# A change to a kernel

A Trainium2 kernel in raw Bass. Each change is traced through the code before it is run; then its result is given, and at the end why.

## The inputs

From the reference program:

~~~python
kernel_name = 'mk_xattn_seq_d2_seqx_r8_f318a0'
~~~

The reference program's inputs, by name, type and shape:

~~~text
x: float32 [64, 64, 128]
ctx_1024: float32 [64, 64, 128]
mask_BxS2_ik0: int32 [64, 64]
L0_xattn_w_qkv: float32 [128, 384]
L0_xattn_b_qkv: float32 [384]
L0_xattn_w_ckv: float32 [128, 256]
L0_xattn_b_ckv: float32 [256]
L0_xattn_g1: float32 [128]
L0_xattn_be1: float32 [128]
L0_xattn_g2: float32 [128]
L0_xattn_be2: float32 [128]
L0_xattn_gf: float32 [128]
L0_xattn_bf: float32 [128]
L0_xattn_w1: float32 [128, 512]
L0_xattn_b1: float32 [512]
L0_xattn_w2: float32 [512, 128]
L0_xattn_b2: float32 [128]
L1_xattn_ln_w: float32 [128]
L1_xattn_ln_b: float32 [128]
L1_xattn_wq: float32 [128, 128]
L1_xattn_bq: float32 [128]
L1_xattn_wk: float32 [128, 128]
L1_xattn_bk: float32 [128]
L1_xattn_wv: float32 [128, 128]
L1_xattn_bv: float32 [128]
L1_xattn_wo: float32 [128, 128]
L1_xattn_bo: float32 [128]
~~~

## The kernel

This version passes the check below. Parts that the changes do not touch are left out, as marked.

~~~python
from collections import namedtuple
from contextlib import ExitStack
import concourse.bass as bass
from concourse import mybir
ALU = mybir.AluOpType
ACT = mybir.ActivationFunctionType
AX_X = mybir.AxisListType.X
F32 = mybir.dt.float32
F16 = mybir.dt.float16
BF16 = mybir.dt.bfloat16
I32 = mybir.dt.int32
P = 128
B, T, D = 64, 64, 128
H, DH, F = 16, 8, 512
CB = 8
CHUNKS = B // CB
TOK = CB * T
TILES = TOK // P
FC = F // P
G = 4
HG = H // G
PARTS = 2
TERMS = 3
ROWS = TERMS * HG * DH
Q_PART = (0, 0, 1)
K_PART = (0, 1, 0)
PAIRS = H // 2
VW = 16
# ... lines 29 to 31 left out
CAUSAL = -1e30
N_VEC = 12 + FC
KEYMASK = 32768.0
FILL = 16 * TERMS * G
Body = namedtuple("Body", "reg base")
FIRST, LAST = -1, CHUNKS
SLOTS = 12
STARTS = ((FIRST, 8), (LAST, 4))
LAG = {"in": -1, "ffn": 0, "out": 1}
def after(i, n=1):
    return Body(i.reg, i.base + n)
def chunk(stage, i):
    return i.base - LAG[stage] + (0 if i.reg is None else i.reg)
def odd(stage, i):
    return (i.base - LAG[stage]) % 2
def runs(stage, i):
    return i.reg is not None or 0 <= i.base - LAG[stage] < CHUNKS
def unit_stage(t):
    return "ffn" if t < 5 else "out" if t < 9 else "in"
def layer(t):
    return 1 if 5 <= t < 9 else 0
def place(t):
    return t + 3 if t < 5 else t - 5 if t < 9 else t - 9
def ahead(i, t, n):
    b = i
    while n:
        t += 1
        if t == SLOTS:
            b, t = after(b), 0
        if b.base > LAST or (b.base == LAST and i.base < LAST):
            return None
        n -= runs(unit_stage(t), b)
    return b, t
def behind(i, t):
    while True:
        t -= 1
        if t < 0:
            i, t = after(i, -1), SLOTS - 1
        if runs(unit_stage(t), i) or (i.base, t) in STARTS:
            return i, t
JOB_LIST = [
    ("q1", 0, "a", "out", 1, "dve"),
    ("ctx_t", 1, "a", "in", 0, "act"), ("k_ctx", 1, "b", "in", 0, "dve"),
    ("x_t", 2, "a", "in", 0, "act"), ("k0", 2, "b", "in", 0, "dve"),
# ... lines 76 to 85 stand in the diff
READER = {name: who for name, _, _, _, _, who in JOB_LIST}
# ... lines 87 to 93 stand in the diff
POOLED = [("keep", "ffn"), ("mask_row", "ffn"), ("gain", "ffn"), ("offset", "ffn"), ("x1_b2", "ffn"),
# ... lines 95 to 105 stand in the diff
        t = name[1]
        return (runs(unit_stage(t), i) or (b, t) in STARTS) and ahead(i, t, 1) is not None
    return runs(stage, i)
def nth(events, i, name, who=None):
    names = [e[0] for e in events]
    def upto(b):
        whole = sum(happens(n, s, a) for a in range(FIRST, b) for n, s in events if who in (None, READER.get(n)))
        part = [e for e in events[:names.index(name) + 1] if who in (None, READER.get(e[0]))]
        return whole + sum(happens(n, s, b) for n, s in part if b >= FIRST)
    n = upto(i.base)
    if i.reg is None:
        return n
    period = len([e for e in events if who in (None, READER.get(e[0]))])
    assert n > 0 and upto(i.base + 1) - n == period
    return i.reg * period + n
def wait(engine, semaphore, value):
    if not isinstance(value, int) or value > 0:
        engine.wait_ge(semaphore, value)
# ... lines 124 to 129 left out
C_ID, C_HH = 0, P
CW = P + HG
C_IDB, C_EQ, C_HK, C_HQ = 0, P, 2 * P, 2 * P + T
CWB = C_HQ + 2 * T
C_S0 = 0
C_S1 = PAIRS * P
CWS = 2 * PAIRS * P
# ... lines 137 to 154 left out
def xattn_program(nc, io, consts, out):
    ctx = ExitStack()
    with ctx:
        def sb(name, shape, dt=F32):
            return ctx.enter_context(nc.sbuf_tensor(name, shape, dt))
        def two(name, shape, dt=F32):
            return [sb(f"{name}{n}", shape, dt) for n in (0, 1)]
        def sem(name):
            return ctx.enter_context(nc.semaphore(name))
        w_qkv = sb("w_qkv", [P, 3 * D])
        w_ckv = sb("w_ckv", [P, 2 * D])
        w1 = sb("w1", [P, F])
        w2 = sb("w2", [P, FC, D])
        w_t = sb("w_t", [P, 4, D])
        vectors = sb("vectors", [N_VEC, P])
        cols = sb("cols", [P, N_VEC])
        (G1, BE1, GF, BF, LW, LB, BQ0, BK0, BKC, BQ1, BK1, BV1) = range(12)
        B1 = 12
        row_g2 = sb("row_g2", [P, D])
        row_be2 = sb("row_be2", [P, D])
        row_b2 = sb("row_b2", [P, D])
        row_bv0 = sb("row_bv0", [P, D])
        row_bo = sb("row_bo", [P, D])
        half = sb("half", [P, TILES])
        cst = sb("cst", [P, CW + CWB])
        cstb = sb("cstb", [P, CWB], BF16)
        spread = sb("spread", [P, CWS], BF16)
        identity = cst[:, C_ID:C_ID + P]
        hh_mask = cst[:, C_HH:C_HH + HG]
# ... lines 184 to 191 left out
        normed_ft = sb("normed_ft", [P, TOK])
        ctx_t = two("ctx_t", [P, TOK])
        q_part = sb("q_part", [P, PARTS, TOK], F16)
        q_diag = sb("q_diag", [P, PARTS, CB, HG, T], F16)
        k_part = sb("k_part", [P, PARTS, CB, 2, T], F16)
        k1_part = sb("k1_part", [P, PARTS, TOK], F16)
        q_stack = two("q_stack", [P, G, CB, HG * T], F16)
        k_stack = two("k_stack", [P, G, CB, 2 * T], F16)
        q1_stack = sb("q1_stack", [P, G, CB, HG * T], F16)
        k1_stack = sb("k1_stack", [P, G, TOK], F16)
        v0 = two("v0", [P, CB, H, VW])
        v1 = sb("v1", [P, TILES, H, 2, VW])
        probs = two("probs", [P, H, T])
        top = sb("top", [P, 2, PAIRS])
        top_rep = two("top_rep", [P, TOPS], BF16)
        top_row = two("top_row", [P, P], BF16)
# ... lines 208 to 213 left out
        o_nat = sb("o_nat", [P, 2, D])
        x1 = two("x1", [P, TILES, D])
        x2 = two("x2", [P, TILES, D])
        hidden = sb("hidden", [P, FC, TOK])
        k1_full = sb("k1_full", [P, TOK])
# ... lines 219 to 225 stand in the diff
        bank = [ctx.enter_context(nc.psum_tensor(f"bank{n}", [P, 512], F32)) for n in range(8)]
# ... lines 227 to 232 stand in the diff
        s_cast = sem("s_cast")
# ... lines 234 to 239 stand in the diff
        s_job = sem("s_job")
        s_act_job = sem("s_act_job")
        s_dve_job = sem("s_dve_job")
        s_hi = sem("s_hi")
        s_diag = sem("s_diag")
        s_k1_lo = sem("s_k1_lo")
        s_kst = sem("s_kst")
        s_qst = sem("s_qst")
        s_k1st = sem("s_k1st")
        s_q1st = sem("s_q1st")
        s_pool = sem("s_pool")
        s_scores_q = sem("s_scores_q")
        s_top = sem("s_top")
        s_scores_k = sem("s_scores_k")
        s_probs = sem("s_probs")
        s_mixed = sem("s_mixed")
        s_o_t = sem("s_o_t")
        s_side = sem("s_side")
        s_side_read = sem("s_side_read")
        s_x1 = sem("s_x1")
        s_stored = sem("s_stored")
        s_step = sem("s_step")
        tokens = lambda a: a.rearrange("(c t b) q d -> c (b q) t d", c=CHUNKS, b=2)
        x_d, ctx_d, out_d = tokens(io["x"]), tokens(io["ctx_1024"]), tokens(out)
        mask_d = io["mask_BxS2_ik0"].rearrange("(c b) k -> c (b k)", c=CHUNKS)
        block = ctx.enter_context(nc.Block())
        def across(v):
            return v.partition_broadcast(P)
        col_of = [("L0_xattn_g1", 0), ("L0_xattn_be1", 0), ("L0_xattn_gf", 0), ("L0_xattn_bf", 0),
# ... lines 269 to 288 stand in the diff
            with engine.Fori(0, CHUNKS - 3, 2) as r:
                body(Body(r, 1))
                body(Body(r, 2))
            body(Body(None, CHUNKS - 1))
# ... lines 293 to 300 stand in the diff
            def body(i):
                diag = q_diag[:].rearrange("p a b h q -> p a b (h q)")
                if runs("in", i):
                    c = chunk("in", i)
                    wait(sp, s_x1, nth(RESIDUALS, after(i, -1), 5))
                    sp.dma_start(x_in[odd("in", i)][:], x_d[c]).then_inc(s_x, 16)
                    if i.base != FIRST:
# ... lines 308 to 330 stand in the diff
                    sp.dma_start(out_d[chunk("out", i)], result[:]).then_inc(s_stored, 16)
            pipeline(sp, body)
            sp.wait_ge(s_stored, 16 * CHUNKS)
        @block.gpsimd
        def _(pool):
            fills = [(half[:], -0.5), (v0[0][:], 0.0), (v0[1][:], 0.0), (top_row[0][:], 0.0), (top_row[1][:], 0.0),
                     (top_rep[0][:], 0.0), (top_rep[1][:], 0.0)]
# ... lines 338 to 361 stand in the diff
                    nc.gpsimd.tensor_tensor(normed_f[:], normed_f[:], rows(row_be2), ALU.add).then_inc(s_pool, 1)
                    root(i, "x1_again")
                    nc.gpsimd.tensor_tensor(x1[o][:], x1[o][:], rows(row_b2), ALU.add).then_inc(s_pool, 1)
# ... lines 365 to 374 stand in the diff
        def _(act):
            def job(i, name):
                wait(act, s_job, nth(JOBS, i, name))
                return dense_bank[BANK[name]]
            def exp(i, t):
                wait(act, s_scores_k, nth(UNITS, i, t))
# ... lines 381 to 385 left out
            def copy_mixed(i, t):
                wait(act, s_mixed, nth(UNITS, i, t))
                if t % 2:
                    wait(act, s_side, nth(SIDES, i, ("nat", t)))
                half_of = (t + 1) % 2
                if layer(t) == 0:
                    dst = o_t[:, :, half_of, :].rearrange("p (s a) q -> p a s q", s=2)
                    src = mixed[:, 0:256].rearrange("p (a s q) -> p a s q", a=2, s=2)
                else:
                    dst = o_t[:, :, half_of, :]
                    src = mixed[:, 0:256].rearrange("p (g q) -> p g q", g=G)
                nc.scalar.copy(dst, src).then_inc(s_o_t, 1)
            def mix(i, t):
                wait(act, s_side, nth(SIDES, i, ("back", t)))
                if i.base > 0:
                    wait(act, s_job, nth(JOBS, after(i, -1), "out"))
                at = 2 * P * BACK.index(t)
                nc.scalar.activation(
                    mix_t[:, at:at + 2 * P].rearrange("p (t s q) -> p s t q", t=2, s=2),
                    side[:, 0:2 * P].rearrange("p (s t q) -> p s t q", s=2, t=2), ACT.Identity,
                    bias=cols[:, BV1:BV1 + 1]).then_inc(s_side_read, 1)
            def high(i, name, dst, src, bias):
                nc.scalar.activation(dst, src, ACT.Identity, bias=cols[:, bias:bias + 1]).then_inc(s_hi, 1)
            def keys(name, i):
                return job(i, name)[:].rearrange("p (b k) -> p b k", k=T)
            def scaled(i, name, dst, gain, offset):
                nc.scalar.activation(dst[:], job(i, name)[:], ACT.Identity, scale=cols[:, gain:gain + 1],
                                     bias=cols[:, offset:offset + 1]).then_inc(s_act_job, 1)
            def dense(i, t, where):
                if (t, where) == (0, "a") and runs("out", i):
                    wait(act, s_diag, nth(DIAGS, after(i, -1), "q0"))
                    high(i, "q1", q_part[:, 0], job(i, "q1")[:], BQ1)
                if (t, where) == (1, "a") and runs("in", i):
                    nc.scalar.copy(ctx_t[odd("in", i)][:], job(i, "ctx_t")[:]).then_inc(s_act_job, 1)
                if (t, where) == (1, "b") and runs("in", i):
                    if i.base > FIRST:
                        wait(act, s_kst, FILL * chunk("in", i))
# ... lines 423 to 425 left out
                if (t, where) == (2, "b") and runs("in", i):
                    high(i, "k0", k_part[:, 0, :, 0, :], keys("k0", i), BK0)
                if (t, where) == (3, "a") and runs("in", i):
                    wait(act, s_diag, nth(DIAGS, i, "q1"))
# ... lines 430 to 447 stand in the diff
                        ins = nc.scalar.copy(v1[r, :, :, s, 0:DH], src[r])
                    ins.then_inc(s_act_job, 1)
                if (t, where) == (11, "b") and runs("ffn", i):
                    scaled(i, "x2_t", normed_ft, LW, LB)
            def body(i):
                for t in range(SLOTS):
                    unit = runs(unit_stage(t), i)
                    if unit:
                        exp(i, t)
                    if t in BACK and runs("out", i):
                        mix(i, t)
                    dense(i, t, "a")
# ... lines 460 to 481 stand in the diff
                    who = READER[other]
                    wait(pe, s_act_job if who == "act" else s_dve_job, nth(JOBS, before, other, who))
                return dense_bank[BANK[name]]
            def transposes(i, name, src):
# ... lines 486 to 489 left out
            def product(i, name, w, src):
                b = open_job(i, name)
                nc.tensor.matmul(b[:], w, src[:], start=True, stop=True).then_inc(s_job, 1)
# ... lines 493 to 498 left out
            def dense(i, t, where):
                o = odd("in", i)
                if (t, where) == (0, "a") and runs("out", i):
                    wait(pe, s_act_job, nth(JOBS, after(i, -1), "x2_t", "act"))
                    product(i, "q1", w_t[:, 0, :], normed_ft)
                if (t, where) == (1, "a") and runs("in", i):
                    pe.wait_ge(s_ctx, 16 * (chunk("in", i) + 1))
                    transposes(i, "ctx_t", ctx_in)
                if (t, where) == (1, "b") and runs("in", i):
                    wait(pe, s_act_job, nth(JOBS, i, "ctx_t", "act"))
# ... lines 509 to 512 left out
                if (t, where) == (2, "b") and runs("in", i):
                    wait(pe, s_act_job, nth(JOBS, i, "x_t", "act"))
# ... lines 515 to 517 left out
                if t in (4, 5) and where == "a" and runs("in", i):
                    name = ("v0a", "v0b")[t - 4]
                    b = open_job(i, name)
                    for n in range(4):
                        at = slice((4 * (t - 4) + n) * T, (4 * (t - 4) + n + 1) * T)
                        nc.tensor.matmul(b[0:T, n * D:(n + 1) * D], normed_t[:, at], w_qkv[:, 2 * D:3 * D],
                                         start=True, stop=True)
                        ins = nc.tensor.matmul(b[T:P, n * D:(n + 1) * D], ctx_t[o][:, at], w_ckv[:, D:2 * D],
                                               start=True, stop=True)
                    ins.then_inc(s_job, 1)
# ... lines 528 to 547 stand in the diff
                    transposes(i, "x2_t", normed_f)
                if (t, where) == (11, "c") and runs("out", i):
                    wait(pe, s_side_read, nth(SIDES, i, ("back", 10)))
                    by_tokens(i, "out", mix_t, w_t[:, 3, :])
            def by_query(i, t):
                c, b, o = chunk(unit_stage(t), i), place(t), odd(unit_stage(t), i)
# ... lines 554 to 561 stand in the diff
                            hide_key.unsqueeze(1).broadcast_to([P, 4, T]), start=True, stop=False,
                            skip_group_check=True)
                        for a in range(4):
                            g, half_of = 2 * n + a // 2, a % 2
# ... lines 566 to 570 left out
                    else:
                        s = 2 * b + n
                        for a in range(PAIRS):
                            ins = nc.tensor.matmul(
                                query_bank[n][:, a * T:(a + 1) * T],
# ... lines 576 to 582 stand in the diff
                    for m in (0, 1):
                        if layer(t) == 0:
                            nc.tensor.matmul(key_bank[n][:, 256 * m:256 * m + 256], k_stack[o][0:ROWS, 2 * n + m, b, :],
                                             q_stack[o][0:ROWS, 2 * n + m, b, :], start=(m == 0), stop=False,
# ... lines 587 to 595 left out
                wait(pe, s_side_read, nth(SIDES, j, ("top", slot)))
# ... lines 597 to 602 left out
            def top_to_rows(i, t, slot):
                wait(pe, s_top, nth(UNITS, i, t))
                wait(pe, s_side_read, nth(SIDES, slot[0], ("top", slot[1])) - 1)
                nc.tensor.transpose(side_rows, top_rep[t % 2][:], identity_b).then_inc(s_side, 1)
            def to_tokens(i, t):
                wait(pe, s_o_t, nth(UNITS, i, t) - 1 if runs(unit_stage(t), i) else nth(UNITS, i, t))
                wait(pe, s_side_read, nth(SIDES, i, ("nat", t)) - 1)
# ... lines 610 to 613 left out
            def to_features(i, t):
                wait(pe, s_side_read, nth(SIDES, i, ("back", t)) - 1)
# ... lines 616 to 618 left out
            def values(i, t):
                wait(pe, s_probs, nth(UNITS, i, t))
                wait(pe, s_o_t, nth(UNITS, i, t) - 1)
# ... lines 622 to 629 left out
                else:
                    for h in range(H):
                        j, g = h % 4, h // 4
                        ins = nc.tensor.matmul(
                            mixed[32 * j:32 * j + 32, T * g:T * g + T],
                            v1[:, b, h].rearrange("p s w -> p (s w)"), pr[:, h, :], start=True, stop=True)
                ins.then_inc(s_mixed, 1)
# ... lines 637 to 659 stand in the diff
            steps = [0]
            def step(ins):
# ... lines 662 to 673 stand in the diff
            def flat(a):
                return a[:].rearrange("p t d -> p (t d)")
            def norm_stats(i, name, src):
                for t in range(TILES):
                    ins = nc.vector.bn_stats(stat6[:, t, :], src[:, t, :])
# ... lines 679 to 684 left out
            def norm_rows(i, name, src, dst):
                wait(dve, s_rstd, nth(NORMS, i, name))
                for t in range(TILES):
                    ins = nc.vector.tensor_scalar(dst[:, t, :], src[:, t, :], mean_var[name][:, t, 0:1],
                                                  rstd[name][:, t:t + 1], ALU.subtract, ALU.mult)
                ins.then_inc(s_norm, 1)
            def low(i, name, src, bias, hi, lo):
# ... lines 692 to 714 stand in the diff
            def copy_rows(i, t, slot):
                wait(dve, s_side, nth(SIDES, slot[0], ("top", slot[1])))
                nc.vector.tensor_copy(top_row[t % 2][0:TOPS], side_rows).then_inc(s_side_read, 1)
            def normalize(i, t):
                wait(dve, s_side, nth(SIDES, i, ("nat", t)))
                if layer(t - 1) == 0:
# ... lines 721 to 725 left out
                    for s in (0, 1):
                        num = nat[:, s].rearrange("p (a w) -> p a w", w=32)[:, :, VW * s:VW * s + DH]
                        ins = nc.vector.tensor_tensor(
# ... lines 729 to 731 left out
                    wait(dve, s_side_read, nth(SIDES, i, ("nat", t)))
                    nc.vector.tensor_tensor(x1[o][:, tile, :], x_in[o][:, tile, :], o_nat[:, 0, :],
                                            ALU.add).then_inc(s_x1, 1)
                else:
# ... lines 736 to 738 left out
                    for s in (0, 1):
                        ins = nc.vector.tensor_tensor(
                            o_nat[:, s, :].rearrange("p (h d) -> p h d", d=DH), nat[:, :, s, 0:DH],
                            both[:, :, s].unsqueeze(2).broadcast_to([P, H, DH]), ALU.mult)
                    ins.then_inc(s_side_read, 1)
            def dense(i, t, where):
                o, f = odd("in", i), odd("ffn", i)
# ... lines 746 to 752 stand in the diff
                if (t, where) == (1, "b") and runs("in", i):
                    low(i, "k_ctx", job(i, "k_ctx")[:].rearrange("p (b k) -> p b k", k=T), BKC,
                        k_part[:, 0, :, 1, :], k_part[:, 1, :, 1, :])
                    if i.base > FIRST:
                        wait(dve, s_job, nth(JOBS, after(i, -1), "out"))
                    norm_rows(i, "x", x_in[o], normed)
                if (t, where) == (2, "b") and runs("in", i):
                    low(i, "k0", job(i, "k0")[:].rearrange("p (b k) -> p b k", k=T), BK0, k_part[:, 0, :, 0, :],
                        k_part[:, 1, :, 0, :])
                if (t, where) == (3, "a") and runs("in", i):
                    low(i, "q0", job(i, "q0")[:], BQ0, q_part[:, 0], q_part[:, 1])
                    if i.base > 0:
# ... lines 765 to 771 stand in the diff
                        v0[o][:, b:b + 4, :, 0:DH], job(i, name)[:].rearrange("p (b h d) -> p b h d", b=4, d=DH),
                        row_bv0[:].rearrange("p (h d) -> p h d", d=DH).unsqueeze(1).broadcast_to([P, 4, H, DH]),
                        ALU.add).then_inc(s_dve_job, 1)
# ... lines 775 to 777 left out
                if (t, where) == (5, "b") and runs("ffn", i):
                    if i.base > 0:
                        wait(dve, s_job, nth(JOBS, after(i, -1), "out"))
                    norm_rows(i, "x1", x1[f], normed_f)
                if (t, where) == (6, "b") and runs("ffn", i):
                    wait(dve, s_pool, nth(POOLED, i, "offset"))
# ... lines 784 to 801 stand in the diff
                    nc.vector.tensor_tensor(k1_part[:, 1], k1_full[:], k1_part[:, 0], ALU.subtract).then_inc(s_k1_lo, 1)
                if (t, where) == (11, "c") and runs("out", i):
                    wait(dve, s_pool, nth(POOLED, after(i, -1), "x2_bo"))
                    if i.base > 1 or i.reg is not None:
                        wait(dve, s_stored, 16 * chunk("out", i))
                    nc.vector.tensor_tensor(flat(result), job(i, "out")[:], flat(x2[odd("out", i)]),
                                            ALU.add).then_inc(s_dve_job, 1)
            def body(i):
# ... lines 810 to 829 stand in the diff
        "L0_xattn_b1", "L0_xattn_w2", "L0_xattn_b2", "L1_xattn_ln_w", "L1_xattn_ln_b", "L1_xattn_wq", "L1_xattn_bq",
        "L1_xattn_wk", "L1_xattn_bk", "L1_xattn_wv", "L1_xattn_bv", "L1_xattn_wo", "L1_xattn_bo"]
def kernel(**inputs):
# ... lines 833 to 837 left out
    arrays, io = {}, {}
    for name in _INS + ["constants"]:
        a = _np.ascontiguousarray(constants() if name == "constants" else inputs[name])
        arrays[f"in_{name}"] = a
        io[name] = nc.dram_tensor(f"in_{name}", a.shape, _mybir.dt.from_np(a.dtype), kind="ExternalInput").ap()
# ... lines 843 to 846 left out
~~~

## The check

Each version is built for the chip and then run in the instruction-level simulator with its race detector on. The run must end, and the outputs must be finite and agree with the reference within bounds. A version can fail by a data race, a semaphore race, a deadlock, NaN or inf, wrong values, a read of memory that it has not written, or a refusal by the build. The simulator fills memory that was never written with NaN and refuses most reads of bytes that still belong to an earlier tile.

## Change 1, to the kernel above

~~~diff
--- before.py
+++ after.py
@@ -76,10 +76,10 @@
     ("q0", 3, "a", "in", 0, "dve"),
     ("v0a", 4, "a", "in", 0, "dve"), ("v0b", 5, "a", "in", 0, "dve"),
     ("f_t", 7, "b", "ffn", 1, "act"),
-    ("w1_0", 8, "a", "ffn", 1, "act"), ("w1_1", 8, "b", "ffn", 1, "act"),
-    ("w1_2", 9, "a", "ffn", 1, "act"), ("w1_3", 9, "b", "ffn", 1, "act"),
-    ("w2", 10, "a", "ffn", 1, "dve"), ("k1", 10, "b", "ffn", 1, "dve"),
-    ("v1", 11, "a", "ffn", 1, "act"), ("x2_t", 11, "b", "ffn", 1, "act"),
+    ("w1_0", 8, "b", "ffn", 0, "act"), ("w1_1", 8, "b", "ffn", 1, "act"),
+    ("w1_2", 8, "b", "ffn", 0, "act"), ("w1_3", 8, "b", "ffn", 1, "act"),
+    ("w2", 9, "b", "ffn", 0, "dve"), ("k1", 10, "a", "ffn", 1, "dve"),
+    ("v1", 10, "b", "ffn", 0, "act"), ("x2_t", 11, "b", "ffn", 1, "act"),
     ("out", 11, "c", "out", 1, "dve")]
 JOBS = [(name, stage) for name, _, _, stage, _, _ in JOB_LIST]
 BANK = {name: bank for name, _, _, _, bank, _ in JOB_LIST}
@@ -87,7 +87,7 @@
 UNITS = [(t, unit_stage(t)) for t in range(SLOTS)]
 NORMS = [("x", "in"), ("x1", "ffn"), ("x1_again", "ffn"), ("x2", "ffn")]
 HIGHS = [("q1", "out"), ("k_ctx", "in"), ("k0", "in"), ("q0", "in"), ("k1", "ffn")]
-DIAGS = [("q1", "out"), ("q0", "in")]
+DIAGS = [("q1_hi", "out"), ("q1", "out"), ("q0_hi", "in"), ("q0", "in")]
 NAT = {1: "ffn", 3: "ffn", 5: "ffn", 7: "out", 9: "out", 11: "in"}
 BACK = (8, 10)
 RESIDUALS = [(t, NAT[t]) for t in (1, 3, 5, 11)]
@@ -95,11 +95,11 @@
           ("x2_bo", "ffn")]
 SIDES = []
 for _t in range(SLOTS):
-    SIDES.append((("top", _t), "top"))
     if _t in NAT:
         SIDES.append((("nat", _t), NAT[_t]))
     if _t in BACK:
         SIDES.append((("back", _t), "out"))
+    SIDES.append((("top", _t), "top"))
 def happens(name, stage, b):
     i = Body(None, b)
     if stage == "top":
@@ -219,7 +219,7 @@
         mix_t = sb("mix_t", [P, TOK])
         mask_in = sb("mask_in", [P, TOK], I32)
         keep = sb("keep", [P, TOK])
-        mask_row = sb("mask_row", [P, TOK], F16)
+        mask_row = two("mask_row", [P, TOK], F16)
         result = sb("result", [P, TILES, D])
         w_nat = k1_full
         spread_in = hidden
@@ -227,6 +227,9 @@
         query_bank, key_bank, dense_bank, side, mixed = bank[0:2], bank[2:4], bank[4:6], bank[6], bank[7]
         side_rows = side[0:TOPS, 0:P // 2].bitcast(BF16)
         s_const = sem("s_const")
+        s_late = sem("s_late")
+        s_cols = sem("s_cols")
+        s_cols_read = sem("s_cols_read")
         s_wt = sem("s_wt")
         s_wt_read = sem("s_wt_read")
         s_setup = sem("s_setup")
@@ -234,6 +237,7 @@
         s_x = sem("s_x")
         s_ctx = sem("s_ctx")
         s_mask = sem("s_mask")
+        s_taken = sem("s_taken")
         s_var = sem("s_var")
         s_rstd = sem("s_rstd")
         s_norm = sem("s_norm")
@@ -269,20 +273,20 @@
                   ("L1_xattn_ln_w", 0), ("L1_xattn_ln_b", 0), ("L0_xattn_b_qkv", 0),
                   ("L0_xattn_b_qkv", D), ("L0_xattn_b_ckv", 0), ("L1_xattn_bq", 0),
                   ("L1_xattn_bk", 0), ("L1_xattn_bv", 0)]
-        loads = [(cst[:], consts[:, 0:CW + CWB]),
-                 (spread_in[:].rearrange("p a b -> p (a b)"), consts[:, CW + CWB:CW + CWB + CWS])]
-        loads += [(w_nat[:, n * D:(n + 1) * D], io[f"L1_xattn_{w}"]) for n, w in enumerate(("wq", "wk", "wv", "wo"))]
-        loads += [(vectors[n:n + 1, :], io[v][o:o + D].rearrange("(a p) -> a p", a=1))
-                  for n, (v, o) in enumerate(col_of)]
-        loads += [(vectors[B1:B1 + FC, :], io["L0_xattn_b1"].rearrange("(c p) -> c p", p=P))]
-        loads += [(w_qkv[:], io["L0_xattn_w_qkv"]), (w_ckv[:], io["L0_xattn_w_ckv"]),
-                  (w1[:], io["L0_xattn_w1"]),
-                  (w2[:], io["L0_xattn_w2"].rearrange("(c p) n -> p c n", p=P))]
-        loads += [(row_g2[:], across(io["L0_xattn_g2"])), (row_be2[:], across(io["L0_xattn_be2"])),
-                  (row_b2[:], across(io["L0_xattn_b2"])), (row_bo[:], across(io["L1_xattn_bo"])),
-                  (row_bv0[0:T], io["L0_xattn_b_qkv"][2 * D:3 * D].partition_broadcast(T)),
-                  (row_bv0[T:P], io["L0_xattn_b_ckv"][D:2 * D].partition_broadcast(T))]
-        N_CONST = 16 * len(loads)
+        first_loads = [(cst[:], consts[:, 0:CW + CWB])]
+        first_loads += [(vectors[n:n + 1, :], io[v][o:o + D].rearrange("(a p) -> a p", a=1))
+                        for n, (v, o) in enumerate(col_of)]
+        first_loads += [(vectors[B1:B1 + FC, :], io["L0_xattn_b1"].rearrange("(c p) -> c p", p=P)),
+                        (w_ckv[:], io["L0_xattn_w_ckv"]), (w_qkv[:], io["L0_xattn_w_qkv"]),
+                        (row_bv0[0:T], io["L0_xattn_b_qkv"][2 * D:3 * D].partition_broadcast(T)),
+                        (row_bv0[T:P], io["L0_xattn_b_ckv"][D:2 * D].partition_broadcast(T))]
+        late_loads = [(spread_in[:].rearrange("p a b -> p (a b)"), consts[:, CW + CWB:CW + CWB + CWS])]
+        late_loads += [(w_nat[:, n * D:(n + 1) * D], io[f"L1_xattn_{w}"])
+                       for n, w in enumerate(("wq", "wk", "wv", "wo"))]
+        late_loads += [(w1[:], io["L0_xattn_w1"]), (w2[:], io["L0_xattn_w2"].rearrange("(c p) n -> p c n", p=P)),
+                       (row_g2[:], across(io["L0_xattn_g2"])), (row_be2[:], across(io["L0_xattn_be2"])),
+                       (row_b2[:], across(io["L0_xattn_b2"])), (row_bo[:], across(io["L1_xattn_bo"]))]
+        N_CONST, N_LATE = 16 * len(first_loads), 16 * len(late_loads)
         def pipeline(engine, body):
             body(Body(None, -1))
             body(Body(None, 0))
@@ -293,8 +297,8 @@
             body(Body(None, CHUNKS))
         @block.sync
         def _(sp):
-            def fill(stack, part, order, filled):
-                for t in range(TERMS):
+            def fill(stack, part, order, filled, terms=range(TERMS)):
+                for t in terms:
                     for g in range(G):
                         rows = slice(HG * DH * g, HG * DH * (g + 1))
                         sp.dma_start(stack[HG * DH * t:HG * DH * (t + 1), g], part[rows, order[t]]).then_inc(filled, 16)
@@ -308,23 +312,27 @@
                         wait(sp, s_act_job, nth(JOBS, after(i, -1), "ctx_t", "act"))
                     sp.dma_start(ctx_in[:], ctx_d[c]).then_inc(s_ctx, 16)
                 if i.base == FIRST:
-                    for dst, src in loads:
+                    for dst, src in first_loads:
                         sp.dma_start(dst, src).then_inc(s_const, 16)
                 if runs("ffn", i):
                     wait(sp, s_pool, nth(POOLED, after(i, -1), "mask_row"))
                     sp.dma_start(mask_in[:], mask_d[chunk("ffn", i)].partition_broadcast(P)).then_inc(s_mask, 16)
                 if runs("out", i):
+                    wait(sp, s_diag, nth(DIAGS, i, "q1_hi"))
+                    fill(q1_stack, diag, Q_PART, s_q1st, (0, 1))
                     wait(sp, s_diag, nth(DIAGS, i, "q1"))
-                    fill(q1_stack, diag, Q_PART, s_q1st)
+                    fill(q1_stack, diag, Q_PART, s_q1st, (2,))
                 if runs("in", i):
                     wait(sp, s_dve_job, nth(JOBS, i, "k0", "dve"))
                     fill(k_stack[odd("in", i)], k_part[:].rearrange("p a b s k -> p a b (s k)"), K_PART, s_kst)
+                    wait(sp, s_diag, nth(DIAGS, i, "q0_hi"))
+                    fill(q_stack[odd("in", i)], diag, Q_PART, s_qst, (0, 1))
                     wait(sp, s_diag, nth(DIAGS, i, "q0"))
-                    fill(q_stack[odd("in", i)], diag, Q_PART, s_qst)
+                    fill(q_stack[odd("in", i)], diag, Q_PART, s_qst, (2,))
                 if runs("ffn", i):
                     wait(sp, s_k1_lo, chunk("ffn", i) + 1)
                     fill(k1_stack, k1_part, K_PART, s_k1st)
-                    sp.dma_start(k1_stack[ROWS:ROWS + 1], mask_row[ROWS:ROWS + 1].unsqueeze(1).broadcast_to(
+                    sp.dma_start(k1_stack[ROWS:ROWS + 1], mask_row[odd("ffn", i)][ROWS:ROWS + 1].unsqueeze(1).broadcast_to(
                         [1, G, TOK])).then_inc(s_k1st, 16)
                 if runs("out", i):
                     wait(sp, s_dve_job, nth(JOBS, i, "out", "dve"))
@@ -338,24 +346,33 @@
             fills += [(v0[n][:, :, :, DH:DH + 1], 1.0) for n in (0, 1)]
             fills += [(v1[:], 0.0), (v1[0:T, :, :, 0, DH:DH + 1], 1.0), (v1[T:P, :, :, 1, DH:DH + 1], 1.0),
                       (k1_stack[ROWS:P], 0.0), (q1_stack[ROWS:P], 0.0), (q1_stack[ROWS:ROWS + 1], KEYMASK)]
+            def set_up():
+                for n, (dst, value) in enumerate(fills):
+                    nc.gpsimd.memset(dst, value).then_inc(s_setup, 1)
+                    pool.wait_ge(s_setup, n + 1)
             def root(i, name):
                 wait(pool, s_var, nth(NORMS, i, name))
                 nc.gpsimd.tensor_tensor(rstd[name][:], var_eps[name][:], half[:], ALU.pow).then_inc(s_rstd, 1)
             def rows(v):
                 return v[:].unsqueeze(1).broadcast_to([P, TILES, D])
             def body(i):
+                if i.base == FIRST:
+                    for dst, src in late_loads:
+                        nc.gpsimd.dma_start(dst, src).then_inc(s_late, 16)
+                    set_up()
+                if runs("ffn", i):
+                    wait(pool, s_mask, 16 * (chunk("ffn", i) + 1))
+                    wait(pool, s_dve_job, nth(JOBS, after(i, -1), "out", "dve"))
                 if runs("in", i):
                     root(i, "x")
+                if i.base == 0:
+                    pool.wait_ge(s_late, N_LATE)
                 if runs("ffn", i):
                     o = odd("ffn", i)
-                    wait(pool, s_mask, 16 * (chunk("ffn", i) + 1))
-                    wait(pool, s_dve_job, nth(JOBS, after(i, -1), "out", "dve"))
-                    if i.base > 0:
-                        wait(pool, s_k1st, (FILL + 16) * chunk("ffn", i))
+                    nc.gpsimd.tensor_scalar(keep[:], mask_in[:], 0, 0, ALU.is_equal, ALU.is_equal).then_inc(s_pool, 1)
+                    nc.gpsimd.tensor_scalar(mask_row[o][:], mask_in[:], 0, -KEYMASK, ALU.is_equal,
+                                            ALU.mult).then_inc(s_pool, 1)
                     root(i, "x1")
-                    nc.gpsimd.tensor_scalar(keep[:], mask_in[:], 0, 0, ALU.is_equal, ALU.is_equal).then_inc(s_pool, 1)
-                    nc.gpsimd.tensor_scalar(mask_row[:], mask_in[:], 0, -KEYMASK,
-                                            ALU.is_equal, ALU.mult).then_inc(s_pool, 1)
                     wait(pool, s_norm, nth(NORMS, i, "x1"))
                     nc.gpsimd.tensor_tensor(normed_f[:], normed_f[:], rows(row_g2), ALU.mult).then_inc(s_pool, 1)
                     wait(pool, s_pool, nth(POOLED, i, "gain"))
@@ -365,10 +382,6 @@
                     root(i, "x2")
                     wait(pool, s_norm, nth(NORMS, i, "x2"))
                     nc.gpsimd.tensor_tensor(x2[o][:], x2[o][:], rows(row_bo), ALU.add).then_inc(s_pool, 1)
-            for n, (dst, value) in enumerate(fills):
-                nc.gpsimd.memset(dst, value).then_inc(s_setup, 1)
-                pool.wait_ge(s_setup, n + 1)
-            pool.wait_ge(s_const, N_CONST)
             pipeline(pool, body)
         N_FILLS = 15
         @block.scalar
@@ -430,18 +443,18 @@
                     high(i, "q0", q_part[:, 0], job(i, "q0")[:], BQ0)
                 if (t, where) == (7, "b") and runs("ffn", i):
                     scaled(i, "f_t", normed_ft, GF, BF)
-                if t in (8, 9) and runs("ffn", i) and where != "c":
-                    f = 2 * (t - 8) + (where == "b")
-                    if f == 0 and i.base > 0:
+                if (t, where) == (8, "b") and runs("ffn", i):
+                    if i.base > 0:
                         wait(act, s_job, nth(JOBS, after(i, -1), "out"))
-                    nc.scalar.activation(hidden[:, f, :], job(i, f"w1_{f}")[:], ACT.Gelu,
-                                         bias=cols[:, B1 + f:B1 + f + 1]).then_inc(s_act_job, 1)
-                if (t, where) == (10, "b") and runs("ffn", i):
+                    for f in range(FC):
+                        nc.scalar.activation(hidden[:, f, :], job(i, f"w1_{f}")[:], ACT.Gelu,
+                                             bias=cols[:, B1 + f:B1 + f + 1]).then_inc(s_act_job, 1)
+                if (t, where) == (10, "a") and runs("ffn", i):
                     wait(act, s_dve_job, nth(JOBS, i, "k1", "dve"))
                     if i.base > 0:
                         wait(act, s_k1st, (FILL + 16) * chunk("ffn", i))
                     nc.scalar.copy(k1_part[:, 0], k1_full[:]).then_inc(s_hi, 1)
-                if (t, where) == (11, "a") and runs("ffn", i):
+                if (t, where) == (10, "b") and runs("ffn", i):
                     src = job(i, "v1")[:].rearrange("p (t h d) -> p t h d", t=TILES, d=DH)
                     for s in (0, 1):
                         r = slice(T * s, T * s + T)
@@ -460,22 +473,20 @@
                     dense(i, t, "b")
                     if unit:
                         copy_mixed(i, t)
-            act.wait_ge(s_wt, 1)
-            nc.scalar.copy(w_t[:].rearrange("p w n -> p (w n)"), query_bank[0][:])
-            nc.scalar.copy(cols[:], query_bank[1][:, 0:N_VEC]).then_inc(s_wt_read, 1)
-            act.wait_ge(s_wt_read, 1)
+                    if (i.base, t) == (FIRST, 11):
+                        act.wait_ge(s_wt, 1)
+                        nc.scalar.copy(w_t[:].rearrange("p w n -> p (w n)"), dense_bank[1][:]).then_inc(s_wt_read, 1)
+            act.wait_ge(s_cols, 1)
+            nc.scalar.copy(cols[:], query_bank[1][:, 0:N_VEC]).then_inc(s_cols_read, 1)
+            act.wait_ge(s_cols_read, 1)
             act.wait_ge(s_setup, N_FILLS)
             pipeline(act, body)
         @block.tensor
         def _(pe):
             pe.wait_ge(s_const, N_CONST)
-            for n in range(4):
-                ins = nc.tensor.transpose(query_bank[0][:, n * D:(n + 1) * D], w_nat[:, n * D:(n + 1) * D], identity)
-            ins = nc.tensor.transpose(query_bank[1][:, 0:N_VEC], vectors[:], cst[0:N_VEC, C_ID:C_ID + N_VEC])
-            ins.then_inc(s_wt, 1)
-            pe.wait_ge(s_wt_read, 1)
-            pe.wait_ge(s_cast, 4)
-            pe.wait_ge(s_setup, N_FILLS)
+            nc.tensor.transpose(query_bank[1][:, 0:N_VEC], vectors[:], cst[0:N_VEC, C_ID:C_ID + N_VEC]).then_inc(
+                s_cols, 1)
+            pe.wait_ge(s_cols_read, 1)
             def open_job(i, name):
                 before, other = job_before(i, name)
                 if before.base >= FIRST:
@@ -528,20 +539,21 @@
                 if (t, where) == (7, "b") and runs("ffn", i):
                     wait(pe, s_norm, nth(NORMS, i, "x1_again"))
                     transposes(i, "f_t", normed_f)
-                if t in (8, 9) and runs("ffn", i) and where != "c":
-                    f = 2 * (t - 8) + (where == "b")
+                if (t, where) == (8, "b") and runs("ffn", i):
                     wait(pe, s_act_job, nth(JOBS, i, "f_t", "act"))
-                    product(i, f"w1_{f}", w1[:, f * P:(f + 1) * P], normed_ft)
-                if (t, where) == (10, "a") and runs("ffn", i):
+                    for f in range(FC):
+                        product(i, f"w1_{f}", w1[:, f * P:(f + 1) * P], normed_ft)
+                if (t, where) == (9, "b") and runs("ffn", i):
                     b = open_job(i, "w2")
+                    wait(pe, s_act_job, nth(JOBS, i, "w1_3", "act"))
                     for n in range(TILES):
                         for f in range(FC):
                             ins = nc.tensor.matmul(b[:, n * D:(n + 1) * D], hidden[:, f, n * P:(n + 1) * P],
                                                    w2[:, f, :], start=(f == 0), stop=(f == FC - 1))
                     ins.then_inc(s_job, 1)
+                if (t, where) == (10, "a") and runs("ffn", i):
+                    product(i, "k1", w_t[:, 1, :], ctx_t[odd("ffn", i)])
                 if (t, where) == (10, "b") and runs("ffn", i):
-                    product(i, "k1", w_t[:, 1, :], ctx_t[odd("ffn", i)])
-                if (t, where) == (11, "a") and runs("ffn", i):
                     by_tokens(i, "v1", ctx_t[odd("ffn", i)], w_t[:, 2, :])
                 if (t, where) == (11, "b") and runs("ffn", i):
                     wait(pe, s_norm, nth(NORMS, i, "x2"))
@@ -554,8 +566,8 @@
                 if t in (5, 9):
                     pe.wait_ge(s_kst if t == 9 else s_k1st, (FILL if t == 9 else FILL + 16) * (c + 1))
                     pe.wait_ge(s_qst if t == 9 else s_q1st, FILL * (c + 1))
-                wait(pe, s_top, nth(UNITS, i, t) - 1)
                 for n in (0, 1):
+                    wait(pe, s_taken, 2 * (nth(UNITS, i, t) - 1) - 1 + n)
                     if layer(t) == 0:
                         nc.tensor.matmul(
                             query_bank[n][:].rearrange("p (a k) -> p a k", a=4)[:, :, 0:T], eye_query,
@@ -576,7 +588,7 @@
                                 q1_stack[:, a // 2, s, P * (a % 2):P * (a % 2) + P],
                                 k1_stack[:, a // 2, s * T:(s + 1) * T], start=(a == 0), stop=(a == PAIRS - 1),
                                 skip_group_check=True)
-                ins.then_inc(s_scores_q, 1)
+                    ins.then_inc(s_scores_q, 1)
             def by_key(i, t):
                 b, o = place(t), odd(unit_stage(t), i)
                 for n in (0, 1):
@@ -637,23 +649,33 @@
             def body(i):
                 for t in range(SLOTS):
                     unit = runs(unit_stage(t), i)
+                    if (i.base, t) == (FIRST, 8):
+                        pe.wait_ge(s_cast, 4)
+                        pe.wait_ge(s_setup, N_FILLS)
+                        pe.wait_ge(s_late, N_LATE)
                     if (i.base, t) in STARTS:
                         by_query(i, t + 1)
                     if unit:
                         by_key(i, t)
-                    if (unit or (i.base, t) in STARTS) and ahead(i, t, 1):
-                        top_to_rows(*ahead(i, t, 1), (i, t))
                     if t in NAT and runs(NAT[t], i):
                         to_tokens(i, t)
                     if t in BACK and runs("out", i):
                         to_features(i, t)
                     dense(i, t, "a")
+                    if (unit or (i.base, t) in STARTS) and ahead(i, t, 1):
+                        top_to_rows(*ahead(i, t, 1), (i, t))
                     if (unit or (i.base, t) in STARTS) and ahead(i, t, 2):
                         by_query(*ahead(i, t, 2))
                     dense(i, t, "b")
                     if unit:
                         values(i, t)
                     dense(i, t, "c")
+                    if (i.base, t) == (FIRST, 11):
+                        for n in range(4):
+                            ins = nc.tensor.transpose(dense_bank[1][:, n * D:(n + 1) * D], w_nat[:, n * D:(n + 1) * D],
+                                                      identity)
+                        ins.then_inc(s_wt, 1)
+                        pe.wait_ge(s_wt_read, 1)
             pipeline(pe, body)
         @block.vector
         def _(dve):
@@ -662,12 +684,14 @@
                 steps[0] += 1
                 ins.then_inc(s_step, 1)
                 dve.wait_ge(s_step, steps[0])
-            dve.wait_ge(s_const, N_CONST)
-            dve.wait_ge(s_setup, N_FILLS)
-            nc.vector.tensor_copy(cstb[:], cst[:, CW:CW + CWB]).then_inc(s_cast, 1)
-            nc.vector.tensor_copy(spread[:], spread_in[:].rearrange("p a b -> p (a b)")).then_inc(s_cast, 1)
-            for n in (0, 1):
-                nc.vector.tensor_copy(top_row[n][T:P], cst[T:P, CW + C_HQ:CW + C_HQ + 2 * T]).then_inc(s_cast, 1)
+            def set_up():
+                dve.wait_ge(s_const, N_CONST)
+                dve.wait_ge(s_late, N_LATE)
+                dve.wait_ge(s_setup, N_FILLS)
+                nc.vector.tensor_copy(cstb[:], cst[:, CW:CW + CWB]).then_inc(s_cast, 1)
+                nc.vector.tensor_copy(spread[:], spread_in[:].rearrange("p a b -> p (a b)")).then_inc(s_cast, 1)
+                for n in (0, 1):
+                    nc.vector.tensor_copy(top_row[n][T:P], cst[T:P, CW + C_HQ:CW + C_HQ + 2 * T]).then_inc(s_cast, 1)
             def job(i, name):
                 wait(dve, s_job, nth(JOBS, i, name))
                 return dense_bank[BANK[name]]
@@ -692,23 +716,23 @@
                 wait(dve, s_hi, nth(HIGHS, i, name))
                 nc.vector.scalar_tensor_tensor(out=lo, in0=src, scalar=cols[:, bias:bias + 1], in1=hi, op0=ALU.add,
                                                op1=ALU.subtract).then_inc(s_dve_job, 1)
-            def diagonal(i, name):
-                wait(dve, s_dve_job, nth(JOBS, i, name, "dve"))
-                for a in range(PARTS):
-                    for s in range(HG):
-                        ins = nc.vector.tensor_scalar(
-                            q_diag[:, a, :, s, :], q_part[:, a, :].rearrange("p (b q) -> p b q", q=T),
-                            hh_mask[:, s:s + 1], None, ALU.mult)
+            def diagonal(a):
+                for s in range(HG):
+                    ins = nc.vector.tensor_scalar(
+                        q_diag[:, a, :, s, :], q_part[:, a, :].rearrange("p (b q) -> p b q", q=T),
+                        hh_mask[:, s:s + 1], None, ALU.mult)
                 ins.then_inc(s_diag, 1)
             def take_top(i, t):
-                wait(dve, s_scores_q, nth(UNITS, i, t))
+                dve.wait_ge(s_scores_q, 2 * nth(UNITS, i, t) - 1)
                 w = 4 if layer(t) == 0 else 8
                 maxima = top[:].rearrange("p n a -> p (n a)")
                 for n in (0, 1):
-                    ins = nc.vector.tensor_reduce(maxima[:, w * n:w * n + w],
-                                                  query_bank[n][:].rearrange("p (a k) -> p a k", a=w), AX_X, ALU.max,
-                                                  negate=True)
-                step(ins)
+                    if n == 1:
+                        dve.wait_ge(s_scores_q, 2 * nth(UNITS, i, t))
+                    nc.vector.tensor_reduce(maxima[:, w * n:w * n + w],
+                                            query_bank[n][:].rearrange("p (a k) -> p a k", a=w), AX_X, ALU.max,
+                                            negate=True).then_inc(s_taken, 1)
+                dve.wait_ge(s_taken, 2 * nth(UNITS, i, t))
                 step(nc.vector.tensor_copy(top_rep[t % 2][:, 0:2 * w], maxima[:, 0:2 * w]))
                 nc.vector.tensor_tensor(top_rep[t % 2][:, 2 * w:4 * w], maxima[:, 0:2 * w],
                                         top_rep[t % 2][:, 0:2 * w], ALU.subtract).then_inc(s_top, 1)
@@ -746,7 +770,10 @@
                 if (t, where) == (0, "a") and runs("out", i):
                     low(i, "q1", job(i, "q1")[:], BQ1, q_part[:, 0], q_part[:, 1])
                     wait(dve, s_qst, FILL * (chunk("ffn", i) + 1 if runs("ffn", i) else CHUNKS))
-                    diagonal(i, "q1")
+                    diagonal(0)
+                if (t, where) == (0, "b") and runs("out", i):
+                    wait(dve, s_dve_job, nth(JOBS, i, "q1", "dve"))
+                    diagonal(1)
                 if (t, where) == (1, "a") and runs("in", i):
                     dve.wait_ge(s_x, 16 * (chunk("in", i) + 1))
                     norm_stats(i, "x", x_in[o])
@@ -765,7 +792,10 @@
                         wait(dve, s_q1st, FILL * (chunk("out", i) + 1))
                     elif i.base > FIRST:
                         wait(dve, s_qst, FILL * chunk("in", i))
-                    diagonal(i, "q0")
+                    diagonal(0)
+                if (t, where) == (3, "b") and runs("in", i):
+                    wait(dve, s_dve_job, nth(JOBS, i, "q0", "dve"))
+                    diagonal(1)
                 if t in (4, 5) and where == "a" and runs("in", i):
                     name, b = ("v0a", "v0b")[t - 4], 4 * (t - 4)
                     nc.vector.tensor_tensor(
@@ -784,18 +814,19 @@
                     norm_stats(i, "x1_again", normed_f)
                 if (t, where) == (7, "a") and runs("ffn", i):
                     norm_rows(i, "x1_again", normed_f, normed_f)
-                if (t, where) == (10, "a") and runs("ffn", i):
+                if (t, where) == (9, "b") and runs("ffn", i):
                     wait(dve, s_pool, nth(POOLED, i, "x1_b2"))
                     nc.vector.tensor_tensor(flat(x2[f]), job(i, "w2")[:], flat(x1[f]), ALU.add).then_inc(s_dve_job, 1)
                     wait(dve, s_dve_job, nth(JOBS, i, "w2", "dve"))
                     norm_stats(i, "x2", x2[f])
-                if (t, where) == (10, "b") and runs("ffn", i):
+                if (t, where) == (10, "a") and runs("ffn", i):
                     if i.base > 0:
                         wait(dve, s_hi, nth(HIGHS, after(i, -1), "k1"))
                     wait(dve, s_pool, nth(POOLED, i, "keep"))
                     nc.vector.scalar_tensor_tensor(
                         out=k1_full[:], in0=job(i, "k1")[:], scalar=cols[:, BK1:BK1 + 1], in1=keep[:], op0=ALU.add,
                         op1=ALU.mult).then_inc(s_dve_job, 1)
+                if (t, where) == (10, "b") and runs("ffn", i):
                     norm_rows(i, "x2", x2[f], normed_f)
                 if (t, where) == (11, "a") and runs("ffn", i):
                     wait(dve, s_hi, nth(HIGHS, i, "k1"))
@@ -810,20 +841,20 @@
                 steps[0] = 0
                 for t in range(SLOTS):
                     unit = runs(unit_stage(t), i) or (i.base, t) in STARTS
+                    if (i.base, t) == (FIRST, 8):
+                        set_up()
                     if (i.base, t) in STARTS:
                         take_top(i, t + 1)
-                    if unit and ahead(i, t, 1):
-                        copy_rows(*ahead(i, t, 1), (i, t))
                     if t in NAT and runs(NAT[t], i):
                         normalize(i, t)
                     dense(i, t, "a")
+                    if unit and ahead(i, t, 1):
+                        copy_rows(*ahead(i, t, 1), (i, t))
                     if unit and ahead(i, t, 2):
                         take_top(*ahead(i, t, 2))
                     dense(i, t, "b")
                     dense(i, t, "c")
                 dve.sem_clear(s_step)
-            dve.wait_ge(s_cast, 4)
-            dve.wait_ge(s_wt_read, 1)
             pipeline(dve, body)
 _INS = ["x", "ctx_1024", "mask_BxS2_ik0", "L0_xattn_w_qkv", "L0_xattn_b_qkv", "L0_xattn_w_ckv", "L0_xattn_b_ckv",
         "L0_xattn_g1", "L0_xattn_be1", "L0_xattn_g2", "L0_xattn_be2", "L0_xattn_gf", "L0_xattn_bf", "L0_xattn_w1",
~~~

### Trace

1. The diff, in order.
- JOB_LIST: all four w1 jobs at (8,"b") on alternating dense banks, w2 at (9,"b") bank 0, k1 at (10,"a") bank 1, v1 at (10,"b") bank 0.
- DIAGS gains `q1_hi` and `q0_hi`. SIDES puts "top" after "nat" and "back".
- `mask_row` is doubled. Semaphores s_late, s_cols, s_cols_read and s_taken are added.
- Loads split: 18 on sync to s_const (288), 11 on gpsimd to s_late (176).
- `fill` takes terms, and the q fills are split (0,1) and (2,).
- Pool: set_up and late loads move into body FIRST. The mask work moves forward and its s_k1st wait goes.
- ACT: the w_t copy moves to (FIRST,11). The w1, k1 and v1 slots move.
- PE: setup waits move to (FIRST,8), the w_nat transposes to (FIRST,11), and s_taken/s_scores_q become per bank. top_to_rows follows dense "a".
- DVE: set_up moves to (FIRST,8), and diagonal is split. copy_rows follows dense "a".

2. Space. `mask_row` adds 512 × 2 = 1024 bytes per partition. The large printed tiles (q_stack 32768, k_stack, q1_stack and v0 16384 each, the rest 8192 or less) leave tens of KiB below the limit, so growth is small.

3. Does any early DVE access outrun its setup? DVE no longer waits s_const or s_setup at the start.
- v0 is memset by Pool and written by DVE at (FIRST,4). Before that, DVE runs `wait(dve, s_rstd, nth(NORMS, i, name))` for "x". Pool's `root(i, "x")` comes after set_up, each memset of which is waited on.
- `cols`: `low` waits s_hi, and ACT passes s_cols_read and s_setup ≥ 15 before its pipeline. Fills number 7+2+3+3 = 15.
- `row_bv0` and `hh_mask` come with first_loads. PE waits 288 before any job, and DVE waits on jobs.

4. Late buffers.
- `row_g2`, `row_be2`, `row_b2` and `row_bo` are read by Pool after `pool.wait_ge(s_late, N_LATE)` at base 0.
- w1, w2 and w_nat are read by PE after its wait at (FIRST,8).
- spread_in is `hidden`, which ACT overwrites at (8,"b") of base 0. That follows a w1 job, hence PE's `s_cast` 4, hence DVE's copy.
- w_nat is `k1_full`, which DVE overwrites after the k1 job, behind PE's transposes.

5. Bank 1 of dense during FIRST. All "in" jobs use bank 0, so the w_nat transposes find dense_bank[1] unused. PE then waits s_wt_read before body 0. ACT reaches its s_wt wait after copy_mixed(11), which PE's values(11) precedes. No cycle forms.

6. Is mask_row safe without Pool's s_k1st wait? Chunk c writes buffer c%2, last read by the DMA of chunk c−2.
- Pool waits for "out" of the previous body, chunk c−2. That result follows by_query(5) of chunk c−2, where PE waits s_k1st `(FILL + 16) * (c + 1)` with its own c: every DMA of that chunk, the mask row's included.
- At base 0 and 1 the buffers are fresh. At base 2 the wait covers chunk 0. In the loop, bases 1 and 2 step by 2, so the parity holds.
- Is the new row written before sync reads it? Sync waits s_k1_lo. DVE earlier waited x1_b2, which follows mask_row in POOLED. Ordered.

7. `keep` and `mask_in`. Pool's "out" wait counts all DVE jobs of the previous body, k1 included (at base 0, the 5 jobs of FIRST). So k1 has read keep. Sync reloads mask_in only after s_pool shows the previous mask_row.
Could these waits before `root(i,"x")` deadlock? DVE needs that root at (1,"b"), after finishing the previous body. Sync issues the mask load before any wait on the present body's Pool work. No cycle.

8. Per-bank queries. Unit N increments s_taken to 2N−1 and 2N. PE waits `2 * (nth(UNITS, i, t) - 1) - 1 + n`, that is 2N−3 for bank 0 and 2N−2 for bank 1: exactly the previous unit's read of that bank. N=1 gives −1 and 0, which `wait` skips. DVE waits scores 2N−1, then 2N.
At (FIRST,8) unit 9 has N=1, and slot 11 gives N=3. Units run on consecutively through LAST, where (LAST,4) starts 5.
Is dropping s_top harmful to top_rep? PE still waits s_top in top_to_rows. Before take_top(u), DVE's copy_rows for u−1 has seen PE's transpose of u−1, so the transpose of u−2 from the same buffer is past. Both reduces finish before the copy, by `dve.wait_ge(s_taken, 2 * ...)`.

9. The side bank. PE order in a slot is to_tokens, to_features, dense "a", top_to_rows, the same as SIDES. Each transpose waits s_side_read at its own number minus one, so ACT and DVE increments cannot overlap. DVE does normalize, dense "a", copy_rows; ACT does mix before dense. PE's dense "a" needs nothing that DVE does after copy_rows. In slot 10, k1 is issued in dense "a", and ACT's wait on k1 follows mix. It closes.
top_row for u is rewritten after top_to_rows, itself behind by_key(u−1) and so by_key(u−2), on PE.

10. Jobs. Bank 0 runs v0b, w1_0, w1_2, w2, v1, then the next ctx_t. Bank 1 runs q1, f_t, w1_1, w1_3, k1, x2_t, out. PE order equals list order, and the ACT and DVE increment orders agree too. The body of `job_before` is left out; its use shows the reader wait.
- In (8,"b"), PE's w1_2 waits for ACT's read of w1_0. ACT's exp(8) and mix(8) need only PE work already issued.
- w2 reads all of hidden after `w1_3`.
- normed_f is rewritten at (10,"b") after w2, behind the f_t transposes. v1 is rewritten after the job at (10,"b"), behind values(8).
- k1_part[:,0] keeps its s_k1st wait, and DVE's k1_lo at (11,"a") waits s_hi.

11. Split diagonals. `Q_PART = (0, 0, 1)`: terms 0 and 1 read part 0, ready at `q1_hi`; term 2 reads part 1. diagonal(0) follows `low`, which waited s_hi; diagonal(1) waits on the DVE job. The fill waits (s_qst, s_q1st) come before diagonal(0) and so cover both parts. ACT's rewrite of q_part waits "q1" or "q0", the second increment of its pair. Each stack receives 8 + 4 = 12 transfers, 192 = FILL.
Sync's q1 fill needs DVE (0,"b"), and PE first needs q1_stack in slot 3. It completes.

12. Weighing. No printed line shows a failure. The riskiest new access is Pool's write of mask_row without s_k1st; the "out" wait, through PE's s_k1st wait at t = 5, closes it. Next is PE's bank-by-bank overwrite, closed by s_taken. The remaining doubt lies in left-out lines. The forecast is a pass.

Verdict before the run: it passes the check (chance of passing: 85 in 100).

### Result

The version deadlocked.

~~~text
DeadlockException: Deadlock detected!
simulate(): machine quiescent with 24 timeline(s) still parked — deadlock:
  core 0 I-126: parked on SemWait { wait: SyncWait { sync_type: semaphore, id: 119, ant_name: Some("s_diag"), wait_mode: sem_ge_imm, wait_value: Some(4), wait_reg: None }, receive_overhead_ns: 0 }
  core 0 I-1527: parked on SemWait { wait: SyncWait { sync_type: semaphore, id: 122, ant_name: Some("s_qst"), wait_mode: sem_ge_imm, wait_value: Some(384), wait_reg: None }, receive_overhead_ns: 12 }
  core 0 I-4347: parked on SemWait { wait: SyncWait { sync_type: semaphore, id: 126, ant_name: Some("s_scores_q"), wait_mode: sem_ge_imm, wait_value: Some(17), wait_reg: None }, receive_overhead_ns: 7 }
[cut]
~~~

## Trying a fix

The message (cut after three waits) describes base 0. In-chunk 1 makes `s_qst` 384 = 2 × 192 PE's wait in `by_query` for unit 9. Units 9–11 at `FIRST` and 0–4 at base 0 make that unit number 9, so DVE's `take_top` waits for `s_scores_q` 2 × 9 − 1 = 17. Sync waits for `s_diag` 4, base 0's "q0". No "out" unit runs at base 0, so `ahead(i, 3, 2)` passes 4 and reaches 9. The change put `diagonal(1)` at (3,"b"), behind that `take_top`: DVE waits for PE, PE for sync's fill, sync for DVE. At base 0 the second half must precede `take_top`. Later bodies reach unit 9 from slot 7, and q1's half at (0,"b") precedes unit 5's query, so both stay.

~~~diff
--- before.py
+++ after.py
@@ -794,5 +794,5 @@
                         wait(dve, s_qst, FILL * chunk("in", i))
                     diagonal(0)
-                if (t, where) == (3, "b") and runs("in", i):
+                if (t, where) == (3, "a" if i.base == 0 else "b") and runs("in", i):
                     wait(dve, s_dve_job, nth(JOBS, i, "q0", "dve"))
                     diagonal(1)
~~~

At base 0 both halves now precede `take_top` of unit 9, so sync sees `s_diag` 4, sends term 2 and brings `s_qst` to 384. Both halves remain behind `low` and the wait for the earlier fill. The order and count of increments stay, so `nth(DIAGS, ...)` holds, and no space is added. The remaining risk is a later fault that this early deadlock hid, in the moved FFN jobs, the mask row or left-out lines. Chance of passing: 86 in 100.

The patched version passed the check.

The run confirms the reading and cures the fault: base 0 now makes both halves before `take_top` waits for unit 9. It was not run on a chip. Only base 0 gives up the order that put `take_top` before the second half; the split increments and split fills stay everywhere. The look-ahead was another place to mend, so that base 0 queries unit 9 after slot 3.

## Why change 1 failed

The deciding rule is in the code: each engine executes its waits in program order, so a wait must not stand before work that it indirectly needs. Before the change, DVE made both parts of the diagonal at `(3, "a")`, ahead of `take_top`, so the same look-ahead was harmless. A chip would hang too: the Trainium skill on debugging hangs names unsatisfiable semaphore waits as a cause.

The trace in hindsight. Step 8's "Units run on consecutively through LAST" holds for the unit numbers that the step counts, but it leaves out that the slots of body 0 are not consecutive: "out" does not run there. The trace never evaluated `ahead` in that body.

Step 11 then tested one fill for a cycle, "Sync's q1 fill needs DVE (0,"b"), and PE first needs q1_stack in slot 3. It completes." The q0 fill, whose last term needs the `diagonal(1)` moved to `(3, "b")`, got no such test.

Listing DVE's slot 3 of body 0 would have shown it: dense "a", `copy_rows`, `take_top` of slot 9, then dense "b". Beside it stands PE's wait on s_qst for `t == 9`. In a steady body `ahead(i, 3, 2)` is slot 5 and slot 9 is queried at slot 7, so tracing a middle trip alone hides the fault. Step 12's "No printed line shows a failure" is false, and so is its "The remaining doubt lies in left-out lines": the deciding lines of the cycle are printed.

To carry over. When a producer moves later within a slot of a software pipeline, list each engine's order in every kind of body, including the prologue and epilogue bodies where a stage is idle, with the look-ahead evaluated there. A look-ahead that skips idle slots can place the consumer's wait before the moved producer.
